# A change to a kernel

A Trainium2 kernel in raw Bass. Each change is traced through the code before it is run; then its result is given, and at the end why.

## The inputs

The reference program's inputs, by name, type and shape:

~~~text
x: float32 [4, 512, 256]
cond_1024: float32 [4, 256]
L0_cond_Wc: float32 [256, 1536]
L0_cond_bc: float32 [1536]
L0_cond_Wq: float32 [256, 256]
L0_cond_bq: float32 [256]
L0_cond_Wk: float32 [256, 256]
L0_cond_bk: float32 [256]
L0_cond_Wv: float32 [256, 256]
L0_cond_bv: float32 [256]
L0_cond_Wo: float32 [256, 256]
L0_cond_bo: float32 [256]
L0_cond_W1: float32 [256, 1024]
L0_cond_b1: float32 [1024]
L0_cond_W2: float32 [1024, 256]
L0_cond_b2: float32 [256]
L1_cond_Wm: float32 [256, 1536]
L1_cond_bm: float32 [1536]
L1_cond_Lam_re: float32 [64]
L1_cond_Lam_im: float32 [64]
L1_cond_B_re: float32 [64, 256]
L1_cond_B_im: float32 [64, 256]
L1_cond_C_re: float32 [256, 64]
L1_cond_C_im: float32 [256, 64]
L1_cond_D_diag: float32 [256]
L1_cond_log_step: float32 [64]
L1_cond_Wc: float32 [256, 512]
L1_cond_bc: float32 [512]
L1_cond_W1: float32 [256, 1024]
L1_cond_b1: float32 [1024]
L1_cond_W2: float32 [1024, 256]
L1_cond_b2: float32 [256]
L2_cond_norm1_g: float32 [256]
L2_cond_norm1_b: float32 [256]
L2_cond_Wq: float32 [256, 256]
L2_cond_Wk: float32 [256, 256]
L2_cond_Wv: float32 [256, 256]
L2_cond_Wo: float32 [256, 256]
L2_cond_norm2_g: float32 [256]
L2_cond_norm2_b: float32 [256]
L2_cond_W1: float32 [256, 1024]
L2_cond_W2: float32 [1024, 256]
L2_cond_ada_W: float32 [256, 1536]
L2_cond_ada_b: float32 [1536]
L3_cond_ln_g: float32 [256]
L3_cond_ln_b: float32 [256]
L3_cond_W1: float32 [256, 256]
L3_cond_b1: float32 [256]
L3_cond_W2: float32 [256, 8192]
L3_cond_b2: float32 [8192]
~~~

## The kernel

This version passes the check below. Parts that the changes do not touch are left out, as marked.

~~~python
from contextlib import ExitStack
import concourse.bass as bass
from concourse import mybir
F32 = mybir.dt.float32
BF16 = mybir.dt.bfloat16
I32 = mybir.dt.int32
ACT = mybir.ActivationFunctionType
ALU = mybir.AluOpType
AX = mybir.AxisListType
P = 128
B, T, D = 4, 512, 256
TT = T // P
DH = D // P
NH, HD = 16, 16
F = 1024
FM = F // P
# ... lines 17 to 20 left out
LN2_HI, LN2_LO = 0.693145751953125, 1.4286068203094172e-06
TWO_PI_A, TWO_PI_B, TWO_PI_C = 6.28125, 0.0019350051879882812, 3.019916050561733e-07
ROUND = 12582912.0
ROWS = {}
for _name, _n in (("cond", 8), ("L0_bq", 2), ("L0_bk", 2), ("L0_b1", 8), ("L1_b1", 8), ("n1g", 2), ("n1b", 2),
                  ("n2g", 2), ("n2b", 2), ("lng", 2), ("lnb", 2), ("L3_b1", 2), ("Dd", 2)):
    ROWS[_name] = (sum(n for _, n in ROWS.values()), _n)
NROWS = sum(n for _, n in ROWS.values())
SHIFT, SCALE, GATE, SHIFT2, SCALE2, GATE2 = range(6)
NG = 16
# ... lines 31 to 36 stand in the diff
    def put(n, *task):
        s.setdefault(n, []).append(task)
    for b in range(B):
# ... lines 40 to 47 stand in the diff
            for at, c in ((q, "Q"), (k, "K")):
                put(at, c, b, half)
                if rope:
                    put(at + (0 if first else 4 if at == o - 12 else 3), "R" + c, b, half)
                put(at + (1 if first else 5), "S" + c, b, half)
                put(at + (1 if first else 20), "W" + c, b, half)
        for g in range(4):
            put((-52 + 6 * (g // 2)) if first else o + (18, 35, 50, 66)[g], "FILL", b, g)
        put(64 * b + 1, "V", b, 0)
        put(64 * b + 4, "V", b, 1)
        put(64 * b + 91, "PJ", b, 0)
        put(64 * b + 94, "PJ", b, 1)
    for G in range(NG):
        put(16 * G - 10, "M", G, 0)
        put(16 * G - 9, "MROW", G, 0)
        put(16 * G + 18, "O", G, 0)
        put(16 * G + 19, "OSAVE", G, 0)
        put(16 * G + 23, "OLOAD", G, 0)
        if G % 2:
            put(16 * G + 27, "RCP", G // 2, 0)
            put(16 * G + 28, "RSAVE", G // 2, 0)
            put(16 * G + 32, "RLOAD", G // 2, 0)
            put(16 * G + 38, "NORM", G // 2, 0)
# ... lines 71 to 77 stand in the diff
    for a, sched in enumerate(scheds):
        for n in sorted(sched):
            for task in sched[n]:
                if task[0] in MISC_KINDS:
                    misc[(a,) + task] = sum(1 for k in misc if k[0] == a)
    with ExitStack() as ctx:
        def sb(name, shape, dt=F32):
            return ctx.enter_context(nc.sbuf_tensor(name, shape, dt))
        def sem(name):
# ... lines 87 to 90 left out
        x = sb("x", [P, B * TT, D])
        WA = sb("WA", [P, 4, DH, D])
        W1 = sb("W1", [P, DH, F])
        W2 = sb("W2", [P, FM, D])
        gates = sb("gates", [P, 2, 2, B, D])
        gate_bias = sb("gate_bias", [P, D])
        bias_bc = sb("bias_bc", [P, 4, D])
        ident = sb("ident", [P, P])
        rot = sb("rot", [P, P])
        rope = sb("rope", [P, 2, T])
        rows = sb("rows", [NROWS, P])
        col = sb("col", [P, NROWS])
        bq16 = sb("bq16", [P, 2])
# ... lines 104 to 115 left out
        xnorm = sb("xnorm", [P, TT, D])
        XN = sb("XN", [P, 2, DH, T])
        tsc = sb("tsc", [P, 4, D])
        PH = sb("PH", [P, 2, 4, T])
# ... lines 120 to 123 left out
        def take(words, dt=F32):
            ap = U[:, at[0]:at[0] + words]
            at[0] += words
            assert at[0] <= UW, at[0]
            return ap if dt == F32 else ap.bitcast(dt)
        QP = [take(1024, BF16).rearrange("p (j t) -> p j t", j=4) for _ in range(4)]
        KP = [take(1024, BF16).rearrange("p (j t) -> p j t", j=4) for _ in range(4)]
        Vt = take(TT * NH * 32).rearrange("p (k h c) -> p k h c", k=TT, h=NH)
        parts = [take(768, BF16).rearrange("p (c t) -> p c t", c=3) for _ in range(4)]
        q32 = [take(T) for _ in range(4)]
        resid = take(T)
        Osb = [take(T) for _ in range(2)]
        Onum = [take(T) for _ in range(2)]
        Oden = [take(T) for _ in range(2)]
        Osum = [take(32) for _ in range(2)]
        yT = take(2 * T).rearrange("p (h t) -> p h t", h=2)
        mx = take(32).rearrange("p (a c) -> p a c", a=2)
        mneg = [take(128, BF16).rearrange("p (i c) -> p i c", i=2) for _ in range(2)]
        rt = [take(T) for _ in range(2)]
        at[0] = 0
        ring = [take(2048).rearrange("p (k n) -> p k n", k=2) for _ in range(4)]
        Wm1 = take(3072).rearrange("p (k n) -> p k n", k=2)
# ... lines 146 to 159 stand in the diff
        ysc = [[take(T) for _ in range(2)] for _ in range(2)]
        yst = [take(T) for _ in range(2)]
        XS = [take(2 * T).rearrange("p (h t) -> p h t", h=2) for _ in range(3)]
        at[0] = 0
        xT = [take(2 * T).rearrange("p (h t) -> p h t", h=2) for _ in range(B)]
        gT = [take(2 * T).rearrange("p (h t) -> p h t", h=2) for _ in range(B)]
        z1 = [take(T) for _ in range(B)]
        z2 = [take(T) for _ in range(B)]
        btr = take(2 * B * D).rearrange("p (a b d) -> p a b d", a=2, b=B)
# ... lines 169 to 171 left out
        c4 = sb("c4", [B, D])
# ... lines 173 to 181 left out
        d_gate = scratch("d_gate", (3, 2, B, D))
        d_parts = scratch("d_parts", (2, 16, P, 3, T), BF16)
        d_o = scratch("d_o", (2, NG, P, T))
        d_rec = scratch("d_rec", (2, NG // 2, 8, T))
        d_low = scratch("d_low", (4, B, 2 * D * RANK // 2))
        ld_cond, ld_bc = sem("ld_cond"), sem("ld_bc")
        ld_rows, ld_const, ld_rope, ld_s5 = sem("ld_rows"), sem("ld_const"), sem("ld_rope"), sem("ld_s5")
# ... lines 189 to 200 left out
        dve_c, pool_c = sem("dve_c"), sem("pool_c")
        cols_ready, silu_e, silu_ready = sem("cols_ready"), sem("silu_e"), sem("silu_ready")
# ... lines 203 to 205 left out
        l3_tr, l3_h, l3_hg, l3_w, l3_wr, l3_bt, l3_ready = (sem(n) for n in (
            "l3_tr", "l3_h", "l3_hg", "l3_w", "l3_wr", "l3_bt", "l3_ready"))
        consts_set = sem("consts_set")
        ln_stats, ln_rstd, ln_done = sem("ln_stats"), sem("ln_rstd"), sem("ln_done")
# ... lines 210 to 216 left out
        def column(name, i):
            return col[:, ROWS[name][0] + i:ROWS[name][0] + i + 1]
# ... lines 219 to 224 left out
        def norm_stats(v, link, k, b, waits, part=None):
# ... lines 226 to 236 left out
        def norm_rstd(pool, link, k):
# ... lines 238 to 242 left out
            pool.tensor_tensor(rs[:, 2, :], rs[:, 0, :], rs[:, 1, :], ALU.mult).then_inc(ln_rstd, 1)
        def norm_apply(v, k, b, waits, part=None):
            v.wait_ge(ln_rstd, k + 1)
# ... lines 246 to 252 left out
        def turn(pe, dst, half, src=None):
            for t in range(TT):
                s_ = xnorm[:, t, half * P:(half + 1) * P] if src is None else src(t)
                ins = pe.transpose(dst[:, t * P:(t + 1) * P], s_, ident[:, :])
# ... lines 257 to 267 left out
        def mod_turn(pe, i, nchunk):
            pe.wait_ge(mod_row, i + 1)
            for f in range(4):
                ins = pe.transpose(PS[:, 7, f * 96:f * 96 + 32 * nchunk], mrow_f[0:32 * nchunk, f * P:(f + 1) * P],
                                   ident[0:32 * nchunk, 0:32 * nchunk])
            ins.then_inc(mod_tr, 1)
# ... lines 274 to 290 left out
        def save_gates(sp, i):
            l = MOD_L[i]
            sp.wait_ge(mod_row, i + 1)
            sp.dma_start(d_gate[l, 0], mrow_f[32:32 + B, 0:D]).then_inc(gate_saved, 16)
            sp.dma_start(d_gate[l, 1], mrow_f[64:64 + B, D:2 * D]).then_inc(gate_saved, 16)
# ... lines 296 to 305 left out
        class Attention:
            def __init__(self, a, before):
# ... lines 308 to 319 left out
                self.xd = sem(n + "x_done")
                self.init = sem(n + "init")
# ... lines 322 to 324 left out
            def steps(self, task):
                for n in range(LEAD, TAIL + 1):
# ... lines 327 to 331 left out
            def lead(self):
                return self.tasks(-100, LEAD)
            def tail(self):
                return self.tasks(TAIL + 1, 1000)
            def pe_task(self, pe):
                def misc_done(ins):
                    ins.then_inc(self.m_full, 1)
                def task(kind, b, i):
# ... lines 340 to 344 left out
                    if kind == "T":
                        pe.wait_ge(ln_done, self.norm0 + b + 1)
                        misc_done(turn(pe, bank(7), i))
                    elif kind in ("Q", "K"):
                        pe.wait_ge(ld_wa, 64 * (self.a + 1))
                        pe.wait_ge(self.m_free, self.idx("T", b, 1) + 1)
# ... lines 351 to 366 left out
                    elif kind == "M":
                        pe.wait_ge(self.sm_free, 8 * (b + 1))
                        misc_done(pe.transpose(PS[0:16, 7, 0:P], mx[:, b % 2, :], ident[:, :]))
# ... lines 370 to 378 left out
            def pe(self, pe):
                for s, n in self.before:
                    pe.wait_ge(s, n)
                for n in self.steps(self.pe_task(pe)):
                    if n == 0:
                        pe.wait_ge(self.init, 1)
                    if 0 <= n < NSTEP:
# ... lines 386 to 390 left out
                        pe.matmul(bank(n % 2), KP[g][0:98, j, kt * P:(kt + 1) * P], QP[g][0:98, j, :],
                                  start=True, stop=True).then_inc(self.st_full, 1)
                    w = n + LOOK
                    if 0 <= w < NSTEP:
# ... lines 395 to 399 left out
                        ins = pe.matmul(bank(2 + w % 4), QP[g][0:96, j, qt * P:(qt + 1) * P], KP[g][0:96, j, :],
# ... lines 401 to 403 left out
                    if n % 4 == 1 and 0 <= (n - 5) // 4 < NG * 4:
# ... lines 405 to 411 left out
                        for j in range(4):
                            ins = pe.matmul(PS[32 * j:32 * j + 32, 6, :], Vt[:, kt, 4 * g + j, :], PH[:, m % 2, j, :],
                                            start=(kt == 0), stop=(kt == 3))
                        ins.then_inc(self.pv_done, 1)
            def act_task(self, act):
                def task(kind, b, i):
                    if kind == "T":
# ... lines 419 to 426 left out
                    elif kind in ("Q", "K"):
# ... lines 428 to 431 left out
                        if self.a == 0:
                            bias = bq16[:, i:i + 1] if kind == "Q" else column("L0_bk", i)
                            ins = nc.scalar.activation(o, bank(7), ACT.Identity, bias=bias,
                                                       scale=1.0 / HD if kind == "Q" else 1.0)
                        else:
                            ins = nc.scalar.activation(o, bank(7), ACT.Copy, scale=HD ** -0.5 if kind == "Q" else 1.0)
                        ins.then_inc(self.m_free, 1)
                    elif kind == "V" and self.a == 1:
# ... lines 440 to 442 left out
                        nc.scalar.activation(Vt[:, 2 * i:2 * i + 2, :, 0:HD],
# ... lines 444 to 451 left out
            def act(self, act):
                for n in self.steps(self.act_task(act)):
                    if 0 <= n < NSTEP:
# ... lines 455 to 459 left out
            def split_part(self, eng, link, kind, b, i, rest):
                zero = czero[:, 0:1].to_broadcast([P, T])
# ... lines 462 to 475 left out
            def dve_task(self, v, link):
                def task(kind, b, i):
                    if kind == "LNS":
                        norm_stats(v, link, self.norm0 + b, b, [(ld_x[b], 16) if self.a == 0 else (mlp1.xd, b + 1)], i)
                    elif kind in ("SQ", "SK") and (b, i) == (0, 0):
                        self.split_part(v, link, kind, b, i, resid)
                    elif kind == "MLS":
                        norm_stats(v, link, self.mlp.norm0, 0, [(self.xd, 2)])
                    elif kind == "MLN":
                        norm_apply(v, self.mlp.norm0, 0, [(self.m_full, self.idx("T", B - 1, 1) + 1)])
                    elif kind == "LNN":
                        norm_apply(v, self.norm0 + b, b, [(self.m_full, self.idx("T", b - 1, 1) + 1)] if b else
                                   [(mlp1.t_full, 2 * B)] if self.a else [], i)
                    elif kind == "V" and self.a == 0:
# ... lines 490 to 494 left out
                        for t in range(2):
                            ins = v.tensor_tensor(Vt[:, 2 * i + t, :, 0:HD],
# ... lines 497 to 523 left out
                    elif kind == "PJ":
                        v.wait_ge(self.m_full, self.idx(kind, b, i) + 1)
                        if b == 0 and i == 0:
                            v.wait_ge(ld_gate[2 * self.a], 16)
                        if b:
                            v.wait_ge(self.xd, 2 * b + i - 1)
                        if b == B - 1:
                            v.wait_ge(self.mlp.xd, 1)
                        v.tensor_tensor(tsc[:, 2 * i:2 * i + 2, :],
                                        bank(7).rearrange("p (t c) -> p t c", t=2),
# ... lines 534 to 539 stand in the diff
                    if 0 <= w < NSTEP and w % 2:
                        u = w // 2
                        G, c = w // 16, (w - 1) % 16
                        v.wait_ge(self.sm_full, u + 1)
                        if u % 8 == 0 and G >= 2:
                            v.wait_ge(self.m_full, self.idx("M", G - 2, 0) + 1)
                        v.tensor_reduce(mx[:, G % 2, c:c + 2], PS[:, 2 + (w - 1) % 4:4 + (w - 1) % 4, :],
                                        AX.X, ALU.max).then_inc(self.sm_free, 1)
            def pool_task(self, pool, link):
                def task(kind, b, i):
                    if kind == "LNS":
# ... lines 551 to 556 left out
                    elif kind == "PJ":
                        if self.a == 0 and i == 0:
                            pool.wait_ge(ld_gate[0], 16)
                            pool.wait_ge(ln_done, self.norm0 + b + 1)
                            link(pool.tensor_tensor(gate_bias[:, :], gates[:, 0, 0, b, :], bias_bc[:, 1, :], ALU.mult))
                            for t in range(TT):
                                ins = pool.tensor_tensor(x[:, TT * b + t, :], x[:, TT * b + t, :], gate_bias[:, :], ALU.add)
                            link(ins)
                        pool.wait_ge(self.m_free, self.idx(kind, b, i) + 1)
                        xs = x[:, TT * b + 2 * i:TT * b + 2 * i + 2, :]
# ... lines 567 to 579 stand in the diff
                def task(kind, b, i):
                    if kind in ("WQ", "WK"):
                        k = kind == "WK"
                        sp.wait_ge(self.split[i], 2 * b + k + 1)
                        sp.dma_start(d_parts[self.a, 4 * b + 2 * i + k], parts[2 * i + k]).then_inc(self.saved[i], 16)
                    elif kind == "FILL":
                        g = i
                        sp.wait_ge(self.saved[g // 2], 32 * (self.b0 + b + 1))
                        if b:
                            sp.wait_ge(self.st_full, 64 * (b - 1) + 16 * (g + 1))
                        q = d_parts[self.a, 4 * b + 2 * (g // 2)]
                        k = d_parts[self.a, 4 * b + 2 * (g // 2) + 1]
                        for dst, src, plan in ((QP[g], q, ("000", "11", "2")), (KP[g], k, ("012", "01", "0"))):
# ... lines 593 to 608 left out
                    elif kind == "OLOAD":
# ... lines 610 to 615 left out
                        sp.dma_start(Onum[hp % 2][r0:r0 + 64, :], src[:, 0:HD, :]).then_inc(self.oloaded[hp % 2], 16)
                        sp.dma_start(Osum[hp % 2][r0:r0 + 64, :], src[:, HD, :].rearrange(
# ... lines 618 to 622 left out
                    elif kind == "RLOAD":
                        sp.wait_ge(self.rsaved[b % 2], 16 * (self.b0 + b // 2 + 1))
                        sp.dma_start(Oden[b % 2], d_rec[self.a, b].unsqueeze(1).to_broadcast([8, HD, T])).then_inc(
                            self.rloaded[b % 2], 16)
                return task
        def share(lead, slot):
            return lead[len(lead) * slot // (2 * FM):len(lead) * (slot + 1) // (2 * FM)]
        class MLP:
            def __init__(self, l, before, xready, norm0, b1, func, bias_row, after, t_free):
# ... lines 632 to 636 left out
                self.w2, self.acc_free, self.xd = sem(n + "w2"), sem(n + "acc_free"), sem(n + "x_done")
# ... lines 638 to 647 left out
            def pe(self, pe, fill, lead):
# ... lines 649 to 653 left out
                for b in range(B):
                    pe.wait_ge(self.t_out, 2 * b + 2)
                    for m in range(FM):
# ... lines 657 to 665 left out
                        if b == B - 1:
                            for task in share(lead, m):
# ... lines 668 to 674 left out
                    for m in range(FM):
                        if b == B - 1:
                            for task in share(lead, FM + m):
                                task()
                        pe.wait_ge(self.h_free, FM * b + m + 1)
                        for t in range(TT):
                            ins = pe.matmul(bank(t, D), H[:, m, t * P:(t + 1) * P], W2[:, m, :],
# ... lines 682 to 685 left out
            def act(self, act, fill, lead):
                for b in range(B):
                    for m in range(FM):
# ... lines 689 to 694 left out
                        if b == B - 1:
                            for task in share(lead, m):
                                task()
                    fill(b)
                for m in range(FM):
                    for task in share(lead, FM + m):
# ... lines 701 to 714 left out
            def dve(self, v, link, side, fill, lead):
                if self.l != 1:
                    self.dve_modulate(v, 0)
                for b in range(B):
                    if b + 1 < B:
                        self.dve_norm(v, link, b + 1)
                        if b == 0 and self.l != 1:
                            for t in self.after.tail():
                                if t[0] == "RCP":
                                    self.after.dve_task(v, link)(*t)
                        self.dve_modulate(v, b + 1)
                        if b == 0 and self.l != 1:
                            for t in self.after.tail():
                                if t[0] == "NORM":
                                    self.after.dve_task(v, link)(*t)
                        side(b)
                    else:
                        for task in lead:
                            task()
                    v.wait_ge(self.w2, b + 1)
                    if b:
                        v.wait_ge(self.xd, b)
                    if b == 0:
                        v.wait_ge(self.after.xd, B if self.l == 1 else 2 * (B - 1))
                    if b == 1 and self.l != 1:
                        v.wait_ge(self.after.xd, 2 * B)
                    v.tensor_tensor(tsc[:, :, :], PS[:, 0:TT, 0:D],
                                    gates[:, self.l % 2, 1, b:b + 1, :].to_broadcast([P, TT, D]),
                                    ALU.mult).then_inc(self.acc_free, 1)
                    if b == 0 and self.l != 1:
                        for t in self.after.tail():
                            if t[0] == "PJ":
                                self.after.dve_task(v, link)(*t)
                    if b + 1 < B:
                        fill(b)
            def pool(self, pool, link, fill, lead):
                for b in range(B):
# ... lines 752 to 754 left out
                    else:
                        for task in lead:
# ... lines 757 to 765 left out
                    pool.tensor_tensor(batch(b), batch(b), tsc[:, :, :], ALU.add).then_inc(self.xd, 1)
# ... lines 767 to 770 left out
        class S5:
            def __init__(self, before, xready, norm0):
# ... lines 773 to 776 left out
                self.c_full, self.acc_free, self.xd = sem("s_c_full"), sem("s_acc_free"), sem("s_x_done")
            def pe(self, pe):
# ... lines 779 to 791 left out
                def outputs(b):
# ... lines 793 to 795 left out
                    for t in range(TT):
# ... lines 797 to 800 left out
                        for a in range(2):
                            ins = pe.matmul(bank(t, D), ysc[b % 2][a][:, c], CT[:, a, :],
# ... lines 803 to 808 left out
                mlp1.pe_transposes(pe, 0)
# ... lines 810 to 826 left out
            def dve(self, v, link):
                def result(b):
                    v.wait_ge(self.c_full, b + 1)
                    if b == 0:
                        v.wait_ge(ld_gate[1], 16)
                        v.wait_ge(mlp0.xd, B)
                    else:
                        v.wait_ge(self.xd, b)
                    v.tensor_tensor(tsc[:, :, :], PS[:, 0:TT, 0:D],
                                    gates[:, 1, 0, b:b + 1, :].to_broadcast([P, TT, D]),
                                    ALU.mult).then_inc(self.acc_free, 1)
                for b in range(B):
# ... lines 839 to 843 left out
                    v.tensor_tensor(bu[0], bank(4), CC, ALU.mult)
                    ins = v.tensor_tensor(bu[1], bank(5), SS, ALU.mult)
# ... lines 846 to 850 left out
                    v.tensor_tensor_scan(yst[b % 2], RR, bu[0], 0.0, ALU.mult, ALU.add).then_inc(self.scan, 1)
                    if b == B - 1:
                        norm_stats(v, link, mlp1.norm0, 0, [(self.xd, 1)])
                    if b:
                        result(b - 1)
                norm_apply(v, mlp1.norm0, 0, [(self.t_full, 2 * B)])
                mlp1.dve_modulate(v, 0)
                result(B - 1)
            def pool(self, pool, link):
                def add(b):
                    pool.wait_ge(self.acc_free, b + 1)
                    pool.tensor_tensor(batch(b), batch(b), tsc[:, :, :], ALU.add).then_inc(self.xd, 1)
                for b in range(B):
# ... lines 864 to 868 left out
                    pool.tensor_tensor(ysc[b % 2][0], yst[b % 2], CC, ALU.mult)
                    pool.tensor_tensor(ysc[b % 2][1], yst[b % 2], SS, ALU.mult).then_inc(self.yprod, 1)
                    if b == B - 1:
                        norm_rstd(pool, link, mlp1.norm0)
# ... lines 873 to 875 left out
        def c_(i):
            return sv[:, i:i + 1]
        (DT, KN, RD, EA, TH, VV, SN, CM, TMP, RAD, CO, NR, NI, FR, FI, SFI, NSFR, DEN, ANG_C, ANG_S, T2, M2SG,
         TWO_N) = range(23)
        def s5_decay(v, link):
# ... lines 881 to 897 left out
            ts(TMP, re, c_(DT), 1.0 / 64, ALU.mult, ALU.mult)
            ts(EA, c_(TMP), 1.0 / 40320, 1.0 / 5040, ALU.mult, ALU.add)
            for q in (1.0 / 720, 1.0 / 120, 1.0 / 24, 1.0 / 6, 0.5, 1.0):
                ts(EA, c_(EA), c_(TMP), q, ALU.mult, ALU.add)
            ts(EA, c_(EA), c_(TMP), None, ALU.mult)
            for _ in range(6):
                stt(EA, c_(EA), 2.0, c_(EA), ALU.add, ALU.mult)
            ts(RAD, c_(EA), 1.0, None, ALU.add)
        def s5_angles(v, link):
# ... lines 907 to 920 left out
            ts(SN, c_(VV), 1.0 / 362880, -1.0 / 5040, ALU.mult, ALU.add)
            for q in (1.0 / 120, -1.0 / 6, 1.0):
                ts(SN, c_(SN), c_(VV), q, ALU.mult, ALU.add)
            ts(SN, c_(SN), c_(TH), None, ALU.mult)
# ... lines 925 to 928 left out
            for _ in range(3):
                ts(TMP, c_(CM), 1.0, 2.0, ALU.add, ALU.mult)
                ts(T2, c_(SN), c_(TMP), None, ALU.mult)
                ts(CM, c_(SN), c_(SN), -2.0, ALU.mult, ALU.mult)
                ts(SN, c_(T2), 1.0, None, ALU.mult)
            ts(CO, c_(CM), 1.0, None, ALU.add)
            stt(NR, c_(EA), c_(CO), c_(CM), ALU.mult, ALU.add)
            ts(NI, c_(RAD), c_(SN), None, ALU.mult)
            ts(DEN, re, re, None, ALU.mult)
            stt(DEN, im, im, c_(DEN), ALU.mult, ALU.add)
            link(v.reciprocal(c_(DEN), c_(DEN)))
            ts(FR, c_(NI), im, None, ALU.mult)
            stt(FR, c_(NR), re, c_(FR), ALU.mult, ALU.add)
            ts(FR, c_(FR), c_(DEN), None, ALU.mult)
            ts(FI, c_(NR), im, None, ALU.mult)
            stt(FI, c_(NI), re, c_(FI), ALU.mult, ALU.subtract)
            ts(FI, c_(FI), c_(DEN), None, ALU.mult)
            ts(SFI, c_(FI), sg, None, ALU.mult)
            ts(NSFR, c_(FR), sg, -1.0, ALU.mult, ALU.mult)
# ... lines 948 to 977 stand in the diff
        def setup_pe(pe):
            pe.wait_ge(ld_cond, 16)
# ... lines 980 to 988 stand in the diff
            nc.scalar.activation(csig[:, :], col[:, 0:8], ACT.Exp, scale=-1.0).then_inc(silu_e, 1)
        def setup_dve(v, link):
            v.memset(cs[:, :, :], 0.0)
            v.memset(cc[:, :, :], 0.0)
            v.memset(lnc[:, :, :], 0.0)
            v.memset(h3[:, :, :], 0.0)
            link(v.memset(czero[:, :], 0.0))
            v.memset(mhalf[:, :], -0.5).then_inc(consts_set, 1)
            v.wait_ge(row_tr, 1)
            v.tensor_copy(col[:, 0:8], PS[:, 5, 0:8]).then_inc(cols_ready, 1)
            v.wait_ge(silu_e, 1)
            link(v.tensor_scalar(csig[:, :], csig[:, :], 1.0, None, ALU.add))
            link(v.reciprocal(csig[:, :], csig[:, :]))
# ... lines 1002 to 1007 stand in the diff
            link(v.tensor_scalar(bq16[:, :], col[:, ROWS["L0_bq"][0]:ROWS["L0_bq"][0] + 2], 1.0 / HD, None, ALU.mult))
        def mod_simple(v, link, i, m, s_shift, s_scale, g=None, b_=None):
            for half in range(2):
                sh, sc = mod[:, m, 0, half, :], mod[:, m, 1, half, :]
                link(v.tensor_scalar(sc, section(i, s_scale, half), 1.0, None, ALU.add))
                if g is None:
                    link(v.tensor_copy(sh, section(i, s_shift, half)))
                else:
                    link(v.scalar_tensor_tensor(out=sh, in0=sc, scalar=column(b_, half),
                                                in1=section(i, s_shift, half), op0=ALU.mult, op1=ALU.add))
                    link(v.tensor_scalar(sc, sc, column(g, half), None, ALU.mult))
        SETS = ((1, Wm1, cc, 3), (2, Wc1, cc, 1), (3, Wm2, cs, 3))
        def tail_pe(pe, att, mlp):
# ... lines 1021 to 1023 left out
        def fill0_pe(pe, slot, b):
            i, W, C, nchunk = SETS[b]
            if slot == 0:
                if b == 0:
                    tail_pe(pe, att0, mlp0)
                pe.wait_ge(mlp0.t_out, 2 * b + 4)
                mod_rows(pe, i, W, C, nchunk, [(ld_mid, 16 * 4)])
            else:
                if b == 0:
                    pe.wait_ge(att0.m_free, PJ0)
                mod_turn(pe, i, nchunk)
# ... lines 1035 to 1053 left out
        def s5_matrices_pe(pe):
            pe.wait_ge(s5_pre, 1)
            pe.wait_ge(mlp0.h_free, FM * B)
            for a in range(2):
                for k in range(DH):
                    pe.transpose(PS[:, 4, (2 * a + k) * P:(2 * a + k + 1) * P], s5W[:, a, k * P:(k + 1) * P], ident[:, :])
                    ins = pe.transpose(PS[:, 5, (2 * a + k) * P:(2 * a + k + 1) * P], s5C[:, a, k, :], ident[:, :])
            ins.then_inc(s5_tr, 1)
        def s5_matrices_dve(v):
            v.wait_ge(s5_tr, 1)
            v.tensor_copy(BT, bank(4).rearrange("p (a k n) -> p a k n", a=2, k=2))
            v.tensor_scalar(CT[:, 0, :], PS[:, 5, 0:D], c_(M2SG), None, ALU.mult)
            v.tensor_scalar(CT[:, 1, :], PS[:, 5, D:2 * D], -2.0, None, ALU.mult).then_inc(s5_ready, 1)
        def adapter_rows(pe, r):
            pe.wait_ge(l3_hg, 2)
            pe.wait_ge(ld_ring[r], 16 * 4)
            if r:
                pe.wait_ge(l3_wr, 1)
# ... lines 1072 to 1077 left out
        def fill1_pe(pe, slot, b):
            pe.wait_ge(mlp1.t_out, 2 * b + 4)
            if (slot, b) == (0, 0):
                pe.wait_ge(l3_ready, 1)
                for k in range(DH):
                    ins = pe.transpose(PS[:, 6, k * 32:k * 32 + B], c4[:, k * P:(k + 1) * P], ident[0:B, 0:B])
# ... lines 1084 to 1107 left out
        def fill1_dve(v, link, b):
            if b == 0:
                v.wait_ge(l3_tr, 1)
                for k in range(DH):
                    ins = v.tensor_scalar(lnc[:, k, 0:B], PS[:, 6, k * 32:k * 32 + B], column("lng", k),
                                          column("lnb", k), ALU.mult, ALU.add)
                ins.then_inc(l3_ready, 1)
            else:
                r = b - 1
                v.wait_ge(l3_w, r + 1)
                v.wait_ge(ld_b2[r], 16 * 4)
                v.tensor_tensor(wrow[r], PS[:, 6:8, :].rearrange("p a b -> p (a b)"), b2row[r],
                                ALU.add).then_inc(l3_wr, 1)
# ... lines 1121 to 1132 left out
        class Low:
            def __init__(self, before, xready):
                self.before, self.xready = before, xready
            def pe(self, pe):
# ... lines 1137 to 1139 left out
                for w in range(2):
                    for b in range(B):
                        for h in range(DH):
                            q = (w * B + b) * DH + h
                            ins = pe.transpose(PS[0:RANK, q // 4, (q % 4) * P:(q % 4 + 1) * P],
                                               raw_a1[:, 1 + 2 * w, b, h, :], ident[:, :])
# ... lines 1146 to 1180 left out
                for b in range(B):
# ... lines 1182 to 1185 left out
                    for t in range(TT):
                        ins = pe.matmul(bank(t, D), z2[b][0:RANK, t * P:(t + 1) * P], btr[0:RANK, 1, b, :],
# ... lines 1188 to 1195 left out
            def dve(self, v, link):
# ... lines 1197 to 1211 left out
                for b in range(B):
                    v.wait_ge(f_o, b + 1)
                    v.tensor_tensor(batch(b), batch(b), PS[:, 0:TT, 0:D], ALU.add).then_inc(f_oo, 1)
# ... lines 1215 to 1220 left out
        att0 = Attention(0, [])
        mlp0 = MLP(0, [(att0.st_read, NSTEP)], (att0.xd, 2), 4, "L0_b1", ACT.Gelu, 2, att0, lambda b: [
            [(att0.sm_free, 8 * NG)], [(att0.o_free, NG), (att0.m_free, att0.idx("PJ", B - 1, 0))],
            [(att0.m_free, PJ0), (mod_ready, 2)], [(mod_ready, 3)]][b])
        s5 = S5([(s5_ready, 1), (mlp0.acc_free, B)], (mlp0.xd, 1), 8)
        mlp1 = MLP(1, [(s5.acc_free, B), (s5.bu_free, B)], (s5.xd, 1), 12, "L1_b1", ACT.Gelu_apprx_tanh, 3, s5,
                   lambda b: [[(s5.t_out, 2 * B)], [], [(l3_ready, 2), (l3_hg, 2)], [(l3_wr, 1)]][b])
        att1 = Attention(1, [(mlp1.acc_free, B), (mlp1.h_free, FM * B)])
        mlp2 = MLP(2, [(att1.st_read, NSTEP)], (att1.xd, 2), 20, None, ACT.Gelu, None, att1, lambda b: [
            [(att1.sm_free, 8 * NG)], [(att1.o_free, NG), (att1.m_free, att1.idx("PJ", B - 1, 0))],
            [(att1.m_free, PJ1)], []][b])
        low = Low([(mlp2.t_out, 2 * B), (mlp2.acc_free, B), (mlp2.h_free, FM * B)], (mlp2.xd, 1))
        att0.mlp, att1.mlp = mlp0, mlp2
        def calls(task, tasks):
            return [lambda t=t: task(*t) for t in tasks]
        block = ctx.enter_context(nc.Block())
        @block.tensor
        def _(pe):
            setup_pe(pe)
            for t in att0.lead():
                att0.pe_task(pe)(*t)
            att0.pe(pe)
# ... lines 1243 to 1245 left out
            mlp0.pe(pe, lambda slot, b: fill0_pe(pe, slot, b), [nothing, s5_first, lambda: s5_matrices_pe(pe)])
            s5.pe(pe)
            def att1_first():
                pe.wait_ge(l3_wr, 2)
                pe.wait_ge(mlp1.t_out, 2 * B)
            mlp1.pe(pe, lambda slot, b: fill1_pe(pe, slot, b),
                    [att1_first] + calls(att1.pe_task(pe), att1.lead()))
            att1.pe(pe)
            mlp2.pe(pe, lambda slot, b: tail_pe(pe, att1, mlp2) if (slot, b) == (0, 0) else None, [])
# ... lines 1255 to 1266 stand in the diff
                att0.act_task(act)(*t)
            att0.act(act)
            mlp0.act(act, nothing, [])
            mlp1.act(act, lambda b: fill1_act(act, b),
                     [nothing] + calls(att1.act_task(act), att1.lead()))
            att1.act(act)
            mlp2.act(act, nothing, [])
            low.act(act)
        @block.vector
        def _(v):
# ... lines 1277 to 1290 stand in the diff
                (s5_decay, s5_angles, s5_tables)[b](v, link)
# ... lines 1292 to 1301 stand in the diff
        @block.gpsimd
        def _(pool):
            link = Chain(pool, pool_c)
            pool.wait_ge(consts_set, 1)
            for t in att0.lead():
                att0.pool_task(pool, link)(*t)
            att0.pool(pool, link)
            mlp0.pool(pool, link, nothing, [lambda: norm_rstd(pool, link, s5.norm0)])
# ... lines 1310 to 1322 stand in the diff
                              ("L0_b1", "L0_cond_b1"), ("L1_b1", "L1_cond_b1"), ("n1g", "L2_cond_norm1_g"),
                              ("n1b", "L2_cond_norm1_b"), ("n2g", "L2_cond_norm2_g"), ("n2b", "L2_cond_norm2_b"),
                              ("lng", "L3_cond_ln_g"), ("lnb", "L3_cond_ln_b"), ("L3_b1", "L3_cond_b1"),
                              ("Dd", "L1_cond_D_diag")):
                r0, n = ROWS[name]
                sp.dma_start(rows[r0:r0 + n, :], A[src].rearrange("(r c) -> r c", c=P)).then_inc(ld_rows, 16)
            for b in range(1, B):
                sp.dma_start(batch(b), A["x"][b].rearrange("(t p) d -> p t d", p=P)).then_inc(ld_x[b], 16)
            save_gates(sp, 0)
            load_gates(sp, 0)
            lead = [t for t in att0.tasks(-100, 1000)]
            for t in lead[:len(att0.lead())]:
                att0.sync_task(sp)(*t)
            sp.dma_start(W1[:, :, :], view(A["L0_cond_W1"])).then_inc(ld_mlp[0], 16)
            sp.dma_start(W2[:, :, :], view(A["L0_cond_W2"])).then_inc(ld_mlp[0], 16)
            sp.dma_start(rot[:, :], A["const_rot"]).then_inc(ld_rope, 16)
            for k in range(2):
                sp.dma_start(rope[:, k, :], A["const_rope"][k]).then_inc(ld_rope, 16)
            sp.dma_start(c4[:, :], A["cond_1024"]).then_inc(ld_s5, 16)
            for k, name in enumerate(("Lam_re", "Lam_im", "log_step")):
                for h in range(2):
                    sp.dma_start(lam[SSM * h:SSM * (h + 1), k:k + 1],
                                 A["L1_cond_" + name].rearrange("(n o) -> n o", o=1)).then_inc(ld_s5, 16)
            sp.dma_start(lam[:, 3:4], A["const_sign"]).then_inc(ld_s5, 16)
            for t in lead[len(att0.lead()):]:
                att0.sync_task(sp)(*t)
            load_mbias(sp, A["L1_cond_bm"], 3)
            sp.wait_ge(att0.pv_done, 4 * NG)
            sp.dma_start(Wm1, view(A["L1_cond_Wm"])).then_inc(ld_mid, 16)
            sp.dma_start(Wc1, view(A["L1_cond_Wc"])).then_inc(ld_mid, 16)
            sp.dma_start(Wm2, view(A["L2_cond_ada_W"])).then_inc(ld_mid, 16)
            sp.dma_start(WL3, view(A["L3_cond_W1"])).then_inc(ld_mid, 16)
            sp.wait_ge(att0.m_free, PJ0)
            for h in range(2):
                for a in range(2):
                    sp.dma_start(s5B[SSM * h:SSM * (h + 1), a, :],
                                 A["L1_cond_B_im" if h != a else "L1_cond_B_re"]).then_inc(ld_bc, 16)
                    for k in range(DH):
                        sp.dma_start(s5C[:, a, k, SSM * h:SSM * (h + 1)],
                                     A["L1_cond_C_im" if h != a else "L1_cond_C_re"][k * P:(k + 1) * P, :]).then_inc(
                                         ld_bc, 16)
            for k, name in enumerate(("L2_cond_Wq", "L2_cond_Wk", "L2_cond_Wv", "L2_cond_Wo")):
                sp.dma_start(WA[:, k], view(A[name])).then_inc(ld_wa, 16)
            save_gates(sp, 1)
            load_mbias(sp, A["L1_cond_bc"], 1)
            load_gates(sp, 1)
            sp.wait_ge(mod_row, 3)
            load_mbias(sp, A["L2_cond_ada_b"], 3)
            save_gates(sp, 3)
            sp.wait_ge(mlp0.w2, B)
            sp.dma_start(W1[:, :, :], view(A["L1_cond_W1"])).then_inc(ld_mlp[1], 16)
            sp.dma_start(W2[:, :, :], view(A["L1_cond_W2"])).then_inc(ld_mlp[1], 16)
            sp.wait_ge(mlp0.xd, B)
            load_gates(sp, 2)
            w3, b3 = view(A["L3_cond_W2"]), A["L3_cond_b2"]
# ... lines 1378 to 1382 left out
            sp.wait_ge(mlp1.t_full, 2)
# ... lines 1384 to 1387 left out
            for r in range(2):
                sp.wait_ge(l3_wr, r + 1)
# ... lines 1390 to 1395 left out
            lead = [t for t in att1.tasks(-100, 1000)]
            for t in lead[:len(att1.lead())]:
                att1.sync_task(sp)(*t)
            sp.wait_ge(mlp1.w2, B)
            sp.dma_start(W1[:, :, :], view(A["L2_cond_W1"])).then_inc(ld_mlp[2], 16)
            sp.dma_start(W2[:, :, :], view(A["L2_cond_W2"])).then_inc(ld_mlp[2], 16)
            for t in lead[len(att1.lead()):]:
                att1.sync_task(sp)(*t)
            low.sync(sp)
def constants():
    import numpy as np
    rot = np.zeros((P, P), np.float32)
    for h in range(P // HD):
        for j in range(HD // 2):
            rot[h * HD + 2 * j + 1, h * HD + j] = -1.0
            rot[h * HD + 2 * j, h * HD + HD // 2 + j] = 1.0
    inv = np.float32(1.0) / np.float32(10000.0) ** (np.arange(0, HD, 2, dtype=np.float32) / np.float32(HD))
    f = np.outer(np.arange(T, dtype=np.float32), inv).astype(np.float32)
    e = np.concatenate([f, f], -1).T
    rope = np.stack([np.tile(np.cos(e), (P // HD, 1)), np.tile(np.sin(e), (P // HD, 1))]).astype(np.float32)
    sign = np.concatenate([-np.ones((SSM, 1)), np.ones((SSM, 1))]).astype(np.float32)
    return {"const_ident": np.eye(P, dtype=np.float32), "const_rot": rot, "const_rope": rope, "const_sign": sign}
def kernel(**inputs):
# ... lines 1419 to 1428 left out
    out = nc.dram_tensor("out_0_dram", (B, T, D), F32, kind="ExternalOutput").ap()
# ... lines 1430 to 1432 left out
~~~

## The check

Each version is built for the chip and then run in the instruction-level simulator with its race detector on. The run must end, and the outputs must be finite and agree with the reference within bounds. A version can fail by a data race, a semaphore race, a deadlock, NaN or inf, wrong values, a read of memory that it has not written, or a refusal by the build. The simulator fills memory that was never written with NaN and refuses most reads of bytes that still belong to an earlier tile.

## Change 1, to the kernel above

~~~diff
--- before.py
+++ after.py
@@ -31,6 +31,7 @@
 NSTEP = NG * 16
 LOOK = 28
 FILLS = 12 * 16
+LEAD, TAIL = -30, NSTEP + 2
 MISC_KINDS = ("V", "T", "Q", "K", "RQ", "RK", "M", "PJ")
 def attention_schedule(rope):
     s = {}
@@ -40,8 +41,8 @@
         o = 64 * (b - 1)
         first = b == 0
         for i in range(2):
-            put(-62 + i if first else o - 42 + 4 * i, "LNS", b, i)
-            put(-60 + i if first else o - 32 + 4 * i, "LNN", b, i)
+            put(-62 + i if first else max(LEAD, o - 42) + 4 * i, "LNS", b, i)
+            put(-60 + i if first else o - 25 + 3 * i, "LNN", b, i)
             put(-58 + i if first else o - 18 + 3 * i, "T", b, i)
         for half in range(2):
             q, k = (-56 + 6 * half, -54 + 6 * half) if first else ((o - 12, o - 5), (o + 8, o + 14))[half]
@@ -71,7 +72,6 @@
     put(215, "MLS", 0, 0)
     put(225, "MLN", 0, 0)
     return s
-LEAD, TAIL = -30, NSTEP + 2
 def build(nc, A, out):
     misc = {}
     scheds = [attention_schedule(False), attention_schedule(True)]
@@ -146,14 +146,15 @@
         Wm2 = take(3072).rearrange("p (k n) -> p k n", k=2)
         Wc1 = take(1024).rearrange("p (k n) -> p k n", k=2)
         WL3 = take(512).rearrange("p (k n) -> p k n", k=2)
-        CC, SS, RR = take(T), take(T), take(T)
+        ROT = take(3 * T).rearrange("p (a t) -> p a t", a=3)
+        CC, SS, RR = ROT[:, 1, :], ROT[:, 2, :], take(T)
         BT = take(512).rearrange("p (a k n) -> p a k n", a=2, k=2)
         CT = take(512).rearrange("p (a n) -> p a n", a=2)
         diagD = take(256).rearrange("p (k n) -> p k n", k=2)
         s5B = take(512).rearrange("p (a n) -> p a n", a=2)
         s5C = take(512).rearrange("p (a k n) -> p a k n", a=2, k=2)
         s5W = take(512).rearrange("p (a n) -> p a n", a=2)
-        s5t = take(T)
+        s5t = take(512).rearrange("p (a n) -> p a n", a=2)
         Wm0 = PH[:, :, :, :].rearrange("p a b t -> p (a b t)")[:, 0:3072].rearrange("p (k n) -> p k n", k=2)
         at[0] = 0
         bu = [take(T) for _ in range(2)]
@@ -534,6 +535,10 @@
                                         gates[:, 0, 0, b:b + 1, :].to_broadcast([P, 2, D]),
                                         ALU.mult).then_inc(self.m_free, 1)
                 return task
+            def set_ones(self, v):
+                for g in range(4):
+                    v.memset(KP[g][96:98, :, :], 1.0)
+                v.memset(Vt[:, :, :, HD:2 * HD], 1.0).then_inc(self.init, 1)
             def dve(self, v, link):
                 for n in self.steps(self.dve_task(v, link)):
                     w = n + LOOK
@@ -567,13 +572,6 @@
                         pool.tensor_tensor(xs, xs, tsc[:, 2 * i:2 * i + 2, :], ALU.add).then_inc(self.xd, 1)
                 return task
             def pool(self, pool, link):
-                if self.a == 0:
-                    pool.wait_ge(ln_rstd, len([t for t in self.lead() if t[0] == "LNS" and t[2] == 1]))
-                else:
-                    pool.wait_ge(mlp1.xd, B)
-                for g in range(4):
-                    link(pool.memset(KP[g][96:98, :, :], 1.0))
-                pool.memset(Vt[:, :, :, HD:2 * HD], 1.0).then_inc(self.init, 1)
                 for n in self.steps(self.pool_task(pool, link)):
                     pass
             def sync_task(self, sp):
@@ -948,30 +946,26 @@
             ts(M2SG, sg, -2.0, None, ALU.mult)
         def s5_tables(v, link):
             v.wait_ge(ld_bc, 16 * 12)
-            link(v.memset(CC[:, 0:1], 1.0))
-            link(v.memset(SS[:, 0:1], 0.0))
-            link(v.memset(RR, 1.0))
-            link(v.tensor_scalar(RR, RR, c_(RAD), None, ALU.mult))
-            link(v.tensor_copy(c_(ANG_C), c_(CO)))
-            link(v.tensor_copy(c_(ANG_S), c_(SN)))
-            n = 1
-            while n < T:
-                link(v.tensor_scalar(s5t[:, 0:n], SS[:, 0:n], c_(ANG_S), -1.0, ALU.mult, ALU.mult))
-                link(v.scalar_tensor_tensor(out=CC[:, n:2 * n], in0=CC[:, 0:n], scalar=c_(ANG_C), in1=s5t[:, 0:n],
-                                            op0=ALU.mult, op1=ALU.add))
-                link(v.tensor_scalar(s5t[:, 0:n], SS[:, 0:n], c_(ANG_C), None, ALU.mult))
-                link(v.scalar_tensor_tensor(out=SS[:, n:2 * n], in0=CC[:, 0:n], scalar=c_(ANG_S), in1=s5t[:, 0:n],
-                                            op0=ALU.mult, op1=ALU.add))
-                link(v.tensor_scalar(c_(TMP), c_(ANG_S), c_(ANG_S), -1.0, ALU.mult, ALU.mult))
-                link(v.tensor_scalar(c_(T2), c_(ANG_S), c_(ANG_C), 2.0, ALU.mult, ALU.mult))
-                link(v.scalar_tensor_tensor(out=c_(ANG_C), in0=c_(ANG_C), scalar=c_(ANG_C), in1=c_(TMP),
-                                            op0=ALU.mult, op1=ALU.add))
-                link(v.tensor_copy(c_(ANG_S), c_(T2)))
-                n *= 2
+            v.memset(ROT[:, 0, 0:1], 0.0)
+            v.memset(ROT[:, 1, 0:1], 1.0)
+            v.memset(ROT[:, 2, 0:1], 0.0)
+            v.memset(RR, 1.0)
+            v.tensor_copy(ROT[:, 1, 1:2], c_(CO))
+            v.tensor_copy(ROT[:, 2, 1:2], c_(SN))
+            link(v.tensor_scalar(ROT[:, 0, 1:2], c_(SN), -1.0, None, ALU.mult))
+            v.tensor_scalar(RR, RR, c_(RAD), None, ALU.mult)
+            m = 1
+            while m < T - 1:
+                n = min(m, T - 1 - m)
+                link(v.tensor_scalar(s5t[:, :, 0:n], ROT[:, 1:3, 1:n + 1], ROT[:, 1, m:m + 1], None, ALU.mult))
+                link(v.scalar_tensor_tensor(out=ROT[:, 1:3, m + 1:m + n + 1], in0=ROT[:, 0:2, 1:n + 1],
+                                            scalar=ROT[:, 2, m:m + 1], in1=s5t[:, :, 0:n], op0=ALU.mult, op1=ALU.add))
+                link(v.tensor_scalar(ROT[:, 0, m + 1:m + n + 1], ROT[:, 2, m + 1:m + n + 1], -1.0, None, ALU.mult))
+                m += n
             for a, (p_, q_) in enumerate(((FR, SFI), (FI, NSFR))):
-                link(v.tensor_scalar(s5t[:, 0:D], s5B[:, 1, :], c_(q_), None, ALU.mult))
-                link(v.scalar_tensor_tensor(out=s5W[:, a, :], in0=s5B[:, 0, :], scalar=c_(p_), in1=s5t[:, 0:D],
-                                            op0=ALU.mult, op1=ALU.add))
+                link(v.tensor_scalar(s5t[:, a, 0:D], s5B[:, 1, :], c_(q_), None, ALU.mult))
+                v.scalar_tensor_tensor(out=s5W[:, a, :], in0=s5B[:, 0, :], scalar=c_(p_), in1=s5t[:, a, 0:D],
+                                       op0=ALU.mult, op1=ALU.add)
             for k in range(DH):
                 ins = v.tensor_scalar(diagD[:, k, :], ident[:, :], column("Dd", k), None, ALU.mult)
             ins.then_inc(s5_pre, 1)
@@ -980,9 +974,9 @@
             pe.wait_ge(ld_const, 16)
             pe.transpose(PS[:, 5, 0:8], rows[0:8, :], ident[0:8, 0:8]).then_inc(row_tr, 1)
             mod_rows(pe, 0, Wm0, cs, 3, [(silu_ready, 1), (ld_wm0, 16)])
+            mod_turn(pe, 0, 3)
             pe.wait_ge(ld_rows, 16 * 12)
             pe.transpose(PS[:, 4, 0:NROWS], rows[:, :], ident[0:NROWS, 0:NROWS]).then_inc(row_tr, 1)
-            mod_turn(pe, 0, 3)
             pe.wait_ge(mod_ready, 1)
         def setup_act(act):
             act.wait_ge(cols_ready, 1)
@@ -1002,6 +996,7 @@
             cond = col[:, 0:8].rearrange("p (b k) -> p k b", k=2)
             v.tensor_tensor(cs[:, :, 0:B], cond, csig[:, :].rearrange("p (b k) -> p k b", k=2), ALU.mult)
             v.tensor_copy(cc[:, :, 0:B], cond).then_inc(silu_ready, 1)
+        def setup_columns(v, link):
             v.wait_ge(row_tr, 2)
             v.tensor_copy(col[:, 8:NROWS], PS[:, 4, 8:NROWS]).then_inc(cols_ready, 1)
             v.wait_ge(cols_ready, 2)
@@ -1255,12 +1250,13 @@
             low.pe(pe)
         @block.scalar
         def _(act):
+            act.dma_start(ident[:, :], A["const_ident"]).then_inc(ld_const, 16)
             act.dma_start(batch(0), A["x"][0].rearrange("(t p) d -> p t d", p=P)).then_inc(ld_x[0], 16)
+            setup_act(act)
             for k, name in enumerate(("L0_cond_Wq", "L0_cond_Wk", "L0_cond_Wv", "L0_cond_Wo")):
                 act.dma_start(WA[:, k], view(A[name])).then_inc(ld_wa, 16)
             for k, name in enumerate(("L0_cond_bv", "L0_cond_bo", "L0_cond_b2", "L1_cond_b2")):
                 act.dma_start(bias_bc[:, k, :], A[name].partition_broadcast(P)).then_inc(ld_bias, 16)
-            setup_act(act)
             act.wait_ge(cols_ready, 2)
             act.wait_ge(mods_set, 1)
             for t in att0.lead():
@@ -1277,14 +1273,16 @@
             link = Chain(v, dve_c)
             setup_dve(v, link)
             lead = att0.lead()
-            for t in lead[:2]:
+            for t in lead[:4]:
                 att0.dve_task(v, link)(*t)
+            att0.set_ones(v)
             mod_evac(v, 0, 3, [])
             v.wait_ge(mod_ready, 1)
             mod_simple(v, link, 0, 0, SHIFT, SCALE)
             mod_simple(v, link, 0, 1, SHIFT2, SCALE2)
             v.tensor_copy(czero2[:, :], czero[:, :]).then_inc(mods_set, 1)
-            for t in lead[2:]:
+            setup_columns(v, link)
+            for t in lead[4:]:
                 att0.dve_task(v, link)(*t)
             att0.dve(v, link)
             def s5_side(b):
@@ -1292,10 +1290,12 @@
             mlp0.dve(v, link, s5_side, lambda b: fill0_dve(v, link, b),
                      [lambda: s5.dve_norm(v, link, 0), lambda: s5_matrices_dve(v)])
             s5.dve(v, link)
-            def att1_first():
+            def att1_ones():
                 v.wait_ge(low_saved, 128)
+                att1.set_ones(v)
             mlp1.dve(v, link, lambda b: cond_norm(v, link) if b == 0 else None,
-                     lambda b: fill1_dve(v, link, b), [att1_first] + calls(att1.dve_task(v, link), att1.lead()))
+                     lambda b: fill1_dve(v, link, b), calls(att1.dve_task(v, link), att1.lead()[:4]) +
+                     [att1_ones] + calls(att1.dve_task(v, link), att1.lead()[4:]))
             att1.dve(v, link)
             mlp2.dve(v, link, nothing, nothing, [])
             low.dve(v, link)
@@ -1310,13 +1310,11 @@
             s5.pool(pool, link)
             mlp1.pool(pool, link, lambda b: cond_norm_pool(pool, link) if b == 0 else None,
                       calls(att1.pool_task(pool, link), att1.lead()))
-            pool.wait_ge(l3_wr, 2)
             att1.pool(pool, link)
             mlp2.pool(pool, link, nothing, [])
         @block.sync
         def _(sp):
             sp.dma_start(rows[0:8, :], A["cond_1024"].rearrange("b (k p) -> (b k) p", p=P)).then_inc(ld_cond, 16)
-            sp.dma_start(ident[:, :], A["const_ident"]).then_inc(ld_const, 16)
             sp.dma_start(Wm0, view(A["L0_cond_Wc"])).then_inc(ld_wm0, 16)
             load_mbias(sp, A["L0_cond_bc"], 3)
             for name, src in (("L0_bq", "L0_cond_bq"), ("L0_bk", "L0_cond_bk"),
~~~

### Trace

1. The hunks in order.
 - `LEAD, TAIL` move above the schedule.
 - `LNS` steps change for b=1, `LNN` steps for b≥1.
 - `CC`, `SS` become planes 1 and 2 of a three-plane `ROT`, `RR` moves by T, and `s5t` is 2×256.
 - New `set_ones` on DVE writes `KP[g][96:98]` and `Vt[..., 16:32]` and increments `init`. The Pool memsets and their waits go.
 - `s5_tables` is rewritten.
 - `setup_pe` puts `mod_turn` (bank 7) before the row transpose (bank 4).
 - `setup_columns` is split out of `setup_dve`.
 - ACT now issues the `ident` DMA first and runs `setup_act` before the `WA` and bias loads.
 - DVE runs four lead tasks, the ones, `mod_evac`, `mod_simple`, then `setup_columns`.
 - In MLP1's lead, the `low_saved` wait moves behind four attention-1 tasks.
 - The Pool wait on `l3_wr` and the SP load of `ident` go.

2. Schedule. For b=1, o=0: `LNS` at max(-30,-42)=-30 and -26, `LNN` at -25 and -22, `T` at -18 and -15. For b=2, o=64: `LNS` 22, 26; `LNN` 39, 42; `T` 46, 49. For b=3: 86, 90; 103, 106; 110, 113. Each group keeps stats, apply, transpose order. `LNN` for b waits for `T(b-1,1)`, at -57 for b=1, so `xnorm` is free.

3. Can the late b=1 norm deadlock? At n=-27 DVE has w=1 and waits `sm_full` 1, from PE's early score steps. PE meets `T(1,0)` only at -18 and needs DVE's `LNN(1,1)` at -22. By then DVE has reduced up to w=5, which PE issued at n=-23. Pool does the rstd at -26, before DVE's apply at -25, and no other Pool task of the printed schedule falls between -30 and -26. No cycle appears.

4. Space. The attention layout: `QP` and `KP` 8192 words, `Vt` 2048 (10240), `parts` 3072 (13312), `q32` 2048 (15360), `resid` 15872, `Osb` 16896, `Onum` 17920, `Oden` 18944, `Osum` 19008, `yT` 20032, `mx` 20064, `mneg` 20320, `rt` 21344. The S5 layout: `WL3` ends at 15872, `ROT` 17408, `RR` 17920, `BT` 18432, `CT` 18944, `diagD` 19200, `s5B` 19712, `s5C` 20224, `s5W` 20736, `s5t` 21248. That is below 21344, so the assert on `UW` holds.

5. Do the shifted S5 buffers hit live attention data? `s5B` and `s5C` now overlap `yT`, `mx` and `mneg`. SP loads them after `sp.wait_ge(att0.m_free, PJ0)`, when the final projection is done. `RR` sits on `Onum[1]`, `diagD` on the end of `Osum`'s neighbourhood and `yT`; DVE writes them in `s5_tables` at b=2, after the tail RCP, NORM and PJ tasks it ran at b=0. This closes.

6. Recurrence in `s5_tables`. Planes are (-sin, cos, sin). For m=1, n=1 the product is `ROT[:,1:3,1:2]` times cos 1, plus `ROT[:,0:2,1:2]` times sin 1: cos 2 = cos²−sin², sin 2 = 2 sin cos. Right. m runs 1, 2, 4, ..., 256; then n=min(256,255)=255 and m=511. Indices 0 to 511 are all written, 0 and 1 by the seeds. `s5t` holds n≤256. Outputs start at m+1 and inputs end at m, so nothing overlaps.

7. Missing links there? The seeds precede `link(v.tensor_scalar(ROT[:, 0, 1:2], ...))`; DVE is strict FIFO by the Trainium skill's engine page, and the linked wait comes after them. `RR` is scaled after that link too. In the last loop `s5t[:, a]` is a separate plane per a, so the unlinked `s5W` write is not a hazard; `s5_pre` is incremented later on the same queue. This closes.

8. `set_ones` `KP` operands: start partition 96, two partitions, bf16 in SBUF, legal for a DVE memset. The last memset carries `init` and the earlier four are ahead of it in the FIFO. `FILL` writes rows below 96 by the `[0:96]` score reads, and V writes columns 0 to HD. PE waits `init` at n==0, before the first `KP[g][0:98]` read.

9. Setup deadlock? ACT issues `ident` and x, then waits `cols_ready` 1, which needs PE's first transpose (`ld_cond`, `ld_const`). Nothing in that chain needs `WA`. DVE then does `LNS` and `LNN` of batch 0, with Pool's rstd gated only by `consts_set` and the stats. PE's `mod_turn` waits `mod_row`, from `mod_evac` or before it, with no `row_tr` 2 in front any more. The second transpose follows and `setup_columns` waits for it. No cycle.

10. Bank 4: DVE now reads the row transpose after `mod_ready`, while PE may go on. The first later printed bank 4 write is score w=2. It needs filled `QP`, hence ACT's Q, hence `act.wait_ge(cols_ready, 2)`, raised by that very copy. Ordered.

11. Bank 7: `ln_done` no longer implies that `mod_simple` is done. PE's `T(0)` is still behind `pe.wait_ge(mod_ready, 1)`. If `section` read bank 7 directly this would collide, but its body is left out; `mod_ready` is named and used elsewhere as the release of the banks. ACT reads the modulation after `mods_set`.

12. `ident` has a new issuing queue, the same semaphore and the same single increment of 16. DVE's `diagD` read follows PE's `row_tr`, which follows `ld_const`.

13. Attention 1. Are `KP` (4096–8192) and `Vt` (8192–10240) free at DVE's `set_ones`? `ring` overlaps `KP`; PE's ring reads end before `l3_w`, which DVE waited for before raising `l3_wr`. `Wm1` was read in MLP0's fills. `XS` is S5's. The dropped Pool wait on `l3_wr` 2 is thus covered by DVE's own order, and `low_saved` 128 comes after it.

14. Does anything depend on `low_saved` preceding `LNN(0)`? Formerly it gated `ln_done`, then PE's T, then ACT's Q and K writes. Now T and the first Q of batch 0 may run while SP's saves from `wrow` are in flight; PE's `att1_first` waits `l3_wr` 2, which says the rows were written, not saved, and `mlp1.t_out`. If `wrow` shared words with `q32`, this would be a race. Its allocation is in left-out lines. The printed layouts of `U` do not contain it, and anything in `PH` would be guarded by `init`, since PE's first st product waits for it. No printed line makes a conflict.

15. Forecast: no fault follows from the printed lines. The riskiest access is batch 0 of attention 1 running ahead of the `low_saved` wait; the DVE ones themselves are closed by `v.wait_ge(low_saved, 128)`. A data race there is the main remaining doubt, and a pass is the likelier result.

Verdict before the run: it passes the check (chance of passing: 70 in 100).

### Result

The version failed with a data race.

~~~text
RaceCondition: Single-core race (core 0)
READ(bq16) without proper synchronization with prior op WRITE(bq16) which is DVE instruction #45, but this READ is only synchronized with DVE instructions through #44.
Prior Instruction I-6212 : DVE TensorScalarPtr wait:S[cols_ready]>=2 out=[dt.float32@bq16_set:[[2, 128], [1, 2]]] in=[dt.float32@col_set+8:[[44, 128], [1, 2]], 0.0625] op0=AluOpType.mult reverse0=False op1=AluOpType.bypass reverse1=False apply_transpose=False is_tensor_scalar_addr=False is_scalar_tensor_tensor=False is_tensor_tensor_scan=False negate_second_output=False  update:S[dve_c]++1
Current Instruction I-4532 : ACT Activation wait:S[a0_misc_full]>=3 out=[dt.float32@U_set+13312:[[21504, 128], [1, 512]]] in=[dt.float32@PS_set+3584:[[4096, 128], [1, 512]], dt.float32@bq16_set:[[2, 128], [1, 1]], 0.0625, 0] func=ActivationFunctionType.Identity  update:S[a0_misc_free]++1
~~~

## Trying a fix

The message says that ACT's Identity activation reads `bq16`, written by DVE instruction #45, while ACT is ordered only behind DVE #44. The write is the last line of `setup_columns`, 1/HD = 0.0625. ACT waits `cols_ready` 2, raised by the column copy before that write, and `mods_set` 1. Before the change the `bq16` write stood in `setup_dve`, ahead of `mods_set`. The change calls `setup_columns` after the `czero2` copy that raises `mods_set`, so neither wait covers the write. A repair has to put a signal that ACT awaits behind the write. Raising `mods_set` after `setup_columns` does this with no new semaphore and keeps the early norms, ones and modulation. `column("L0_bk", i)` is covered by `cols_ready` 2; no other printed reader of `bq16` shows.

~~~diff
--- before.py
+++ after.py
@@ -1281,6 +1281,6 @@
             mod_simple(v, link, 0, 0, SHIFT, SCALE)
             mod_simple(v, link, 0, 1, SHIFT2, SCALE2)
+            setup_columns(v, link)
             v.tensor_copy(czero2[:, :], czero[:, :]).then_inc(mods_set, 1)
-            setup_columns(v, link)
             for t in lead[4:]:
                 att0.dve_task(v, link)(*t)
~~~

The linked `bq16` write now precedes the copy that raises `mods_set`, and ACT waits for that before its lead tasks. PE's second row transpose needs `mod_turn` and `ld_rows`, neither of which printed code ties to `mods_set`, so no cycle is added. Counts and space stay the same. The remaining risk is a race that this one hid, above all in attention 1, whose first tasks run ahead of `low_saved`; left-out allocations decide it. Chance of passing: 83 in 100.

The patched version passed the check.

The pass bears out the cause: with `mods_set` raised behind the `bq16` write, ACT's read is ordered; the patched version was not run on a chip. The patch cures the fault. ACT already waited for the column copy; its `T` tasks now wait for the `bq16` write too. A semaphore raised by that write and awaited before the first Q activation would also do.

## Why change 1 failed

The rule is that engines run in parallel and synchronize only through semaphores, as the Trainium skill's architecture page states. Before the change at least two orders protected the read: the write in `setup_dve` came before `mods_set`, and also before `LNN`, whose `ln_done` PE's transposes need. With `lead[:4]` moved ahead, the second went as well. A chip has the same unordered read. PE's transposes, ACT's `T` tasks and PE's product lie between, so a wrong bias is possible there rather than certain.

The trace in hindsight. Step 10 came to the spot: it quoted `act.wait_ge(cols_ready, 2)`, "raised by that very copy", and used it for bank 4 only. It did not look at the `bq16` write, which comes after that increment. Step 11 noted that `ln_done` no longer implies `mod_simple` is done, but did not extend this to the moved `setup_columns`; its "ACT reads the modulation after `mods_set`" left out ACT's other operand, `bq16`.

Step 9 followed `setup_columns` for deadlock alone. Listing what it writes (`col[:, 8:NROWS]`, `bq16`) and the first reader of each would have shown the gap. Step 15's "no fault follows from the printed lines" is false: the write, the increments before it, ACT's two waits and the read are printed, and only a wait in left-out lines could have closed the gap.

The word sums of step 4 recount correctly. The doubt of step 14 over `low_saved` is not what the message reports; the patched version keeps that order and passes the check.

To carry over. When a block of writes moves behind a semaphore increment that used to come after it, list every buffer the block writes and check that each read on another engine that needs the new value is ordered, directly or through other engines, behind an increment at or after that write. An increment raised midway through the block does not cover the writes after it.
